# A change to a kernel

A Trainium2 kernel in Tile for eight cores. Each change is traced through the code before it is run; then its result is given, and at the end why.

## The kernel

This version passes the check below.

~~~python
import numpy as np
import ml_dtypes
import concourse.tile as tile
from concourse import mybir
from concourse.libnrt import PhysicalAddress, get_dma_mask_from_physical, logical_to_physical_core_id
F32 = mybir.dt.float32
BF = mybir.dt.bfloat16
HF = mybir.dt.float16
ALU = mybir.AluOpType
ACT = mybir.ActivationFunctionType
AX = mybir.AxisListType
ENG = mybir.EngineType
NEG = -1e30
EPS = 1e-5
MAGIC = 1024.0
def input_shard_spec():
    ax = ("core_a", "core_b", "hbm")
    return {"x": (ax, None, None), "ctx_4096": (ax, None, None), "L0_ffn_weight": (ax, None)}
def _consts():
    bf = ml_dtypes.bfloat16
    r = np.arange(64)
    mB = np.where(r[None, :] > r[:, None], NEG, 0.0)
    slopes = 2.0 ** (-0.25 * (np.arange(32) + 1.0))
    def pad(m):
        o = np.zeros((128, m.shape[1]))
        o[:m.shape[0]] = m
        return o
    dd = np.concatenate([np.eye(64), np.eye(64)], axis=1)
    bl = np.concatenate([dd, np.ones((3, 128))])
    tl = np.concatenate([dd, np.tile(np.tile(r, 2)[None, :], (3, 1))])
    bones = np.kron(np.eye(2), np.ones((64, 64)))
    main = np.concatenate([np.eye(128), pad(mB), pad(mB.T), pad(bl), pad(tl), bones, dd.T], axis=1).astype(bf)
    def split3(v):
        v = v.astype(np.float64)
        hi = v.astype(bf)
        r1 = v - hi.astype(np.float64)
        lo = r1.astype(bf)
        return np.stack([hi, lo, (r1 - lo.astype(np.float64)).astype(bf)])
    order = [hb * 4 + j for j in range(4) for hb in range(8)]
    sB = split3((slopes[order][:, None] * r[None, :]).reshape(-1))
    sT = split3(np.repeat(slopes[order], 64))
    rows = np.concatenate([sB, sT], axis=1).astype(bf)
    return main, rows
def kernel(tc, ins, outs):
    nc = tc.nc
    V, S, G, T = nc.vector, nc.scalar, nc.gpsimd, nc.tensor
    out = outs[0]
    x_d, ctx_d = ins["x"], ins["ctx_4096"]
    wqkv_d, wo_d = ins["L0_attn_Wqkv"], ins["L0_attn_Wo"]
    w_d, bias_d, gw_d = ins["L0_ffn_weight"], ins["L0_ffn_bias"], ins["L0_ffn_gate_w"]
    ics_d, ocs_d = ins["L0_ffn_in_channel_scale"], ins["L0_ffn_out_channel_scale"]
    main_np, rows_np = _consts()
    main_d = nc.inline_tensor(main_np, name="k_main")
    rows_d = nc.inline_tensor(rows_np, name="k_rows")
    with tc.tile_pool(name="sb", bufs=1) as sb, \
         tc.tile_pool(name="ps", bufs=1, space=tile.bass.MemoryType.PSUM) as ps:
        def bank(i, shape, dt=F32):
            return ps.tile(shape, dt, tag=f"bank{i}", name=f"bank{i}")
        def st(shape, dt, name):
            return sb.tile(shape, dt, name=name)
        S.preload_act_table_set("natural_log_exp_and_others")
        def load(q, o, i):
            return q.dma_start(out=o, in_=i)
        x_sb = st([128, 1024], BF, "x_sb")
        sc = st([128, 4], BF, "sc")
        main = st([128, 704], BF, "main")
        wsh = st([128, 1024], BF, "wsh")
        wqkv = st([128, 8, 1088], BF, "wqkv")
        wo = st([128, 8, 1024], BF, "wo")
        bias = st([128, 1024], BF, "bias")
        NCH, CW = 4, 256
        ctx = [st([128, 2, 8, CW], BF, f"ctx{c}") for c in range(NCH)]
        snames = ["L0_xattn_x1_scale", "L0_xattn_x1_zp", "L0_xattn_x2_scale", "L0_xattn_x2_zp"]
        pieces = [(c, k0, b) for c in range(NCH) for k0 in (0, 4) for b in range(2)]
        def load_piece(c, k0, b):
            load(nc.sync, ctx[c][:, b, k0:k0 + 4],
                 ctx_d[b, k0 * 128:(k0 + 4) * 128, c * CW:(c + 1) * CW].rearrange("(kt p) n -> p kt n", p=128))
        load(nc.sync, x_sb[:], x_d[:, :, :].rearrange("b s d -> (b s) d"))
        load(nc.gpsimd, sc[:, 1:2], ins[snames[1]][:].partition_broadcast(128))
        for i in (2, 3, 0):
            load(nc.scalar, sc[:, i:i + 1], ins[snames[i]][:].partition_broadcast(128))
        for p in pieces:
            load_piece(*p)
        load(nc.sync, wsh[:], w_d[:, :])
        for i in range(4):
            load(nc.sync, wqkv[:, 2 * i:2 * i + 2], wqkv_d[i * 256:(i + 1) * 256, :].rearrange("(kt p) n -> p kt n", p=128))
        woS = st([128, 1024], BF, "woS")
        pid = nc.sync.partition_id()
        load(nc.sync, woS[:], wo_d[:, :].rearrange("(g blk d) n -> blk g d n", g=4, blk=8)[tile.bass.ds(pid, 1)].rearrange("a g d n -> (a g) d n"))
        wo_v = wo_d[:, :].rearrange("(g blk d) n -> g d blk n", g=4, blk=8)
        for g in range(4):
            load(nc.sync, wo[g * 32:(g + 1) * 32], wo_v[g])
        load(nc.sync, bias[:], bias_d[:].partition_broadcast(128))
        cB = st([67, 32, 64], BF, "cB")
        cT = st([67, 32, 64], BF, "cT")
        load(nc.gpsimd, main[:, 0:128], main_d[:, 0:128])
        load(nc.gpsimd, main[:, 128:704], main_d[:, 128:704])
        load(nc.gpsimd, cB[64:67].rearrange("p a b -> p (a b)"), rows_d[:, 0:2048])
        load(nc.gpsimd, cT[64:67].rearrange("p a b -> p (a b)"), rows_d[:, 2048:4096])
        gw = st([8, 1024], BF, "gw")
        load(nc.gpsimd, gw[:], gw_d[:, :])
        ics = st([8, 1024], BF, "ics")
        load(nc.gpsimd, ics[:], ics_d[:, :])
        ocs = st([8, 1024], BF, "ocs")
        load(nc.gpsimd, ocs[:], ocs_d[:, :])
        ident = main[:, 0:128]
        blh = main[0:67, 256:384]
        tlh = main[0:67, 384:512]
        bones = main[:, 512:640]
        dd = main[:, 640:704]
        epst = st([128, 1], F32, "epst")
        vs = st([128, 2, 2, 32], BF, "vs")
        scf = st([128, 4], F32, "scf")
        s1, z1, s2, z2 = (scf[:, i:i + 1] for i in range(4))
        der = st([128, 8], F32, "der")
        inv1, inv2, zm1, zm2, s12, nsz = (der[:, i:i + 1] for i in range(6))
        bn1 = st([128, 2, 6], F32, "bn1")
        bn2 = st([128, 4, 6], F32, "bn2")
        mv1 = st([128, 2], F32, "mv1")
        mv2 = st([128, 2], F32, "mv2")
        lr1 = st([128, 2], F32, "lr1")
        lr2 = st([128, 2], F32, "lr2")
        ab = st([128, 2], F32, "ab")
        qa = st([128, 1024], HF, "qa")
        q1c = st([128, 1024], HF, "q1c")
        rs = st([128, 2], F32, "rs")
        identh = st([128, 128], HF, "identh")
        q1T = st([128, 8, 128], HF, "q1T")
        xb = st([128, 1024], F32, "xb")
        x1 = st([128, 1024], F32, "x1")
        gwT = st([128, 8, 8], BF, "gwT")
        wmine = st([128, 1024], BF, "wmine")
        wall = st([128, 8, 1024], BF, "wall")
        wbmine = st([128, 16], BF, "wbmine")
        wball = st([128, 8, 16], BF, "wball")
        every = st([128, 8, 1024], BF, "every")
        mine = st([128, 1024], BF, "mine")
        xn = st([128, 1024], BF, "xn2")
        xT = st([128, 8, 128], BF, "xT2")
        dvar = st([128, 128], F32, "dvar")
        r2b = st([128, 128], F32, "r2b")
        ones32 = st([128, 128], F32, "ones32")
        wk4 = st([128, 8, 4, 32], BF, "wk4")
        qT = st([128, 8, 128], BF, "qT")
        kT = st([128, 128], BF, "kT")
        nm = st([128, 32], F32, "nm")
        dg = st([128, 4, 8, 64], BF, "dg")
        PT = st([128, 4, 8, 64], BF, "PT")
        rd = st([128, 4, 256], F32, "rd")
        aT = st([128, 8, 128], BF, "aT")
        wbf = st([128, 1], F32, "wbf")
        x1m = st([128, 1024], BF, "x1m")
        onesb = st([128, 1], BF, "onesb")
        def rstd(lr, var, **kw):
            S.activation(lr[:, 0:1], var, ACT.Ln, bias=epst[:], **kw)
            S.activation(lr[:, 1:2], lr[:, 0:1], ACT.Exp, scale=-0.5)
            return lr[:, 1:2]
        def qscale(i, eng, lo=0, hi=4):
            c, k0, b = pieces[i]
            raw = ctx[c][:, b, k0 + lo:k0 + hi]
            if eng is not S:
                eng.tensor_scalar(raw.bitcast(HF), raw, inv2, zm2, ALU.mult, ALU.add)
            else:
                S.activation(raw.bitcast(HF), raw, ACT.Identity, bias=zm2, scale=inv2)
        def qclip(i, eng, lo=0, hi=4):
            c, k0, b = pieces[i]
            qf = ctx[c][:, b, k0 + lo:k0 + hi].bitcast(HF)
            eng.tensor_scalar(qf, qf, MAGIC, MAGIC + 255.0, ALU.max, ALU.min)
        def filler(n, o):
            for _ in range(n):
                T.matmul(o, lhsT=ident, rhs=main[:, 0:256], start=True, stop=True, skip_group_check=True)
        def s1_mm(c, k0):
            for kt in range(k0, k0 + 4):
                for b in range(2):
                    T.matmul(acc[c][b * 64:(b + 1) * 64], lhsT=q1T[:, kt, b * 64:(b + 1) * 64], rhs=ctx[c][:, b, kt].bitcast(HF),
                             start=kt == 0, stop=kt == 7)
        def evac1(c):
            sl = slice(c * CW, (c + 1) * CW)
            V.scalar_tensor_tensor(x1[:, sl], acc[c][:], s12, xb[:, sl], ALU.mult, ALU.add)
        def stats1(c):
            V.bn_stats(bn2[:, c], x1[:, c * CW:(c + 1) * CW])
        with tc.manual_schedule(engines={ENG.PE, ENG.Activation, ENG.DVE}), \
             tc.collective(replica_groups=[list(range(8))], shared_outs=[wball[:], wall[:], every[:]], sems=6) as cc:
            with tc.manual_schedule(engines={ENG.Pool}):
                V.memset(epst[:], EPS)
                G.memset(onesb[:], 1.0)
                G.memset(ones32[:], 1.0)
                V.memset(vs[:], 0.0)
                V.memset(vs[0:64, 0, 1], 1.0)
                V.memset(vs[64:128, 1, 1], 1.0)
                for i in range(2):
                    V.bn_stats(bn1[:, i], x_sb[:, i * 512:(i + 1) * 512])
                V.bn_aggr(mv1[:], bn1[:])
                m1, r1 = mv1[:, 0:1], rstd(lr1, mv1[:, 1:2])
                V.tensor_copy(scf[:, 2:4], sc[:, 2:4])
                V.reciprocal(inv2, s2)
                V.tensor_scalar(zm2, z2, MAGIC, None, ALU.add)
                qscale(0, V)
                qscale(1, S)
                V.tensor_copy(scf[:, 0:2], sc[:, 0:2])
                V.reciprocal(inv1, s1)
                V.tensor_scalar(zm1, z1, MAGIC, None, ALU.add)
                qclip(0, V)
                V.tensor_tensor(ab[:, 0:1], r1, inv1, ALU.mult)
                V.tensor_tensor(s12, s1, s2, ALU.mult)
                V.scalar_tensor_tensor(ab[:, 1:2], ab[:, 0:1], m1, zm1, ALU.mult, ALU.subtract)
                V.scalar_tensor_tensor(nsz, s12, -1.0, zm2, ALU.mult, ALU.mult)
                V.tensor_scalar(qa[:], x_sb[:], ab[:, 0:1], ab[:, 1:2], ALU.mult, ALU.subtract)
                qscale(2, S)
                qscale(3, G)
                V.tensor_copy(identh[:], ident)
                V.tensor_scalar(qa[:], qa[:], MAGIC, MAGIC + 255.0, ALU.max, ALU.min)
                qclip(1, V)
                V.tensor_scalar(q1c[:], qa[:], zm1, None, ALU.subtract)
                fb = bank(7, [128, 256])
                for _ in range(21):
                    T.matmul(fb[:, 0:128], lhsT=ident, rhs=ident, start=True, stop=True, skip_group_check=True)
                qt = bank(4, [128, 8, 128], HF)
                for kt in range(8):
                    T.transpose(qt[:, kt], q1c[:, kt * 128:(kt + 1) * 128], identh[:])
                filler(4, fb[:])
                qscale(4, V)
                qclip(2, V)
                qscale(5, S)
                qscale(6, S)
                qclip(4, V)
                V.tensor_copy(q1T[:, 0:4], qt[:, 0:4])
                V.tensor_copy(q1T[:, 4:8], qt[:, 4:8])
                ones = st([128, 1], HF, "ones")
                G.memset(ones[:], 1.0)
                onef = st([128, 1], F32, "onef")
                G.memset(onef[:], 1.0)
                rsp = bank(5, [128, 1])
                acc = [bank(c, [128, CW]) for c in range(NCH)]
                qclip(3, V)
                G.tensor_copy(cB[0:64], main[0:64, 128:192].unsqueeze(1).to_broadcast([64, 32, 64]))
                qscale(7, G)
                s1_mm(0, 0)
                for kt in range(8):
                    T.matmul(rsp[:], lhsT=q1T[:, kt], rhs=ones[:], start=kt == 0, stop=kt == 7)
                filler(2, fb[:])
                qclip(5, V)
                qscale(8, V)
                V.tensor_tensor(rs[:, 1:2], rsp[:], nsz, ALU.mult)
                for c in range(4):
                    sl = slice(c * 256, c * 256 + 256)
                    G.tensor_scalar(xb[:, sl], x_sb[:, sl], onef[:], rs[:, 1:2], ALU.mult, ALU.add)
                s1_mm(0, 4)
                filler(1, fb[:])
                qscale(9, S)
                qclip(8, V)
                qclip(6, V)
                qclip(7, V)
                s1_mm(1, 0)
                filler(1, fb[:])
                qscale(10, S)
                evac1(0)
                qclip(9, V)
                stats1(0)
                s1_mm(1, 4)
                filler(2, fb[:])
                qscale(11, G)
                qscale(12, S)
                qscale(13, G)
                evac1(1)
                qclip(10, V)
                stats1(1)
                s1_mm(2, 0)
                filler(1, fb[:])
                qclip(11, V)
                s1_mm(2, 4)
                filler(3, fb[:])
                tpg = bank(6, [128, 8, 8], BF)
                for kt in range(8):
                    T.transpose(tpg[:, kt], gw[:, kt * 128:(kt + 1) * 128], ident[0:8, 0:8])
                qscale(14, S)
                S.copy(gwT[:], tpg[:])
                qclip(12, V)
                qclip(13, V)
                s1_mm(3, 0)
                qscale(15, V)
                qclip(14, V)
                qclip(15, V, 0, 2)
                qclip(15, V, 2, 4)
                evac1(2)
                stats1(2)
                s1_mm(3, 4)
                evac1(3)
                stats1(3)
                tpw = bank(7, [128, 8, 128], BF)
                for ht in range(8):
                    T.transpose(tpw[:, ht], wsh[:, ht * 128:(ht + 1) * 128], ident)
                S.activation(wmine[:, 0:1024], tpw[:].rearrange("p a b -> p (a b)"), ACT.Sign)
                G.tensor_copy(cT[0:64], main[0:64, 192:256].unsqueeze(1).to_broadcast([64, 32, 64]))
            sB = []
            def sB_const(j):
                s = bank(4 + j, [128, 8, 64])
                T.matmul(s[:], lhsT=blh, rhs=cB[:, j * 8:(j + 1) * 8], start=True, stop=False, skip_group_check=True)
                sB.append(s)
            for j in range(4):
                sB_const(j)
            V.bn_aggr(mv2[:], bn2[:])
            m2 = mv2[:, 0:1]
            V.tensor_scalar(xn[:, 0:512], x1[:, 0:512], m2, None, ALU.subtract)
            V.tensor_scalar(xn[:, 512:1024], x1[:, 512:1024], m2, None, ALU.subtract)
            V.tensor_scalar(dvar[:], ident, mv2[:, 1:2], None, ALU.mult)
            r2 = rstd(lr2, mv2[:, 1:2])
            tpa = [bank(0, [128, 4, 128], BF), bank(2, [128, 4, 128], BF)]
            varb = bank(1, [128, 128])
            def x_T(kt):
                T.transpose(tpa[kt // 4][:, kt % 4], xn[:, kt * 128:(kt + 1) * 128], ident)
            for kt in range(8):
                x_T(kt)
            V.tensor_copy(xT[:, 0:4], tpa[0][:])
            V.tensor_copy(xT[:, 4:8], tpa[1][:])
            T.matmul(varb[:], lhsT=ones32[:], rhs=dvar[:], start=True, stop=True)
            S.activation(r2b[:], varb[:], ACT.Ln, bias=epst[:])
            S.activation(r2b[:], r2b[:], ACT.Exp, scale=-0.5)
            kv = bank(1, [128, 512])
            for i in range(4):
                wk_ins = G.tensor_copy(wk4[:, 2 * i:2 * i + 2], wqkv[:, 2 * i:2 * i + 2, 1024:1056].unsqueeze(2).to_broadcast([128, 2, 4, 32]))
            qpb = [bank(2, [128, 1, 128]), bank(0, [128, 3, 128]), bank(3, [128, 4, 128])]
            qp = [(qpb[0], 0)] + [(qpb[1], i) for i in range(3)] + [(qpb[2], i) for i in range(4)]
            def kv_mm(kt):
                T.matmul(kv[:, 0:128], lhsT=wk4[:, kt].rearrange("p a b -> p (a b)"), rhs=xT[:, kt], start=kt == 0, stop=kt == 7, skip_group_check=True)
                T.matmul(kv[:, 128:160], lhsT=xT[:, kt], rhs=wqkv[:, kt, 1056:1088], start=False, stop=kt == 7, skip_group_check=True)
            def q_mm(ms, kt):
                for m in ms:
                    T.matmul(qp[m][0][:, qp[m][1]], lhsT=wqkv[:, kt, m * 128:(m + 1) * 128], rhs=xT[:, kt],
                             start=kt == 0 and qp[m][1] == 0, stop=kt == 7, skip_group_check=True)
            for kt in range(8):
                q_mm((4, 5, 6, 7), kt)
                if kt >= 2:
                    kv_mm(kt - 2)
                if kt == 5:
                    q_mm((0, 1, 2, 3), 0)
                    q_mm((0, 1, 2, 3), 1)
                    q_mm((0, 1, 2, 3), 2)
            kv_mm(6)
            kv_mm(7)
            for ms in ((1, 2, 3), (0,)):
                for kt in range(3, 8):
                    q_mm(ms, kt)
            S.activation(woS[:], woS[:], ACT.Identity, scale=-1.0 / 1024.0, accum_out=wbf[:])
            S.activation(wbmine[:], wbf[:].to_broadcast([128, 16]), ACT.Copy)
            inc = cc.remote_dma_broadcast_einops(
                wball[:], wbmine[:],
                remote_sem=cc.sems[0], repeat="R p f -> S p R f")
            cc.wait_inc(cc.sems[0], inc, acquire=[wball[:]])
            inc = cc.remote_dma_broadcast_einops(
                wall[:], wmine[:],
                remote_sem=cc.sems[5], repeat="R p f -> S p R f")
            cc.wait_inc(cc.sems[5], inc, acquire=[wall[:]])
            V.scalar_tensor_tensor(kT[:], kv[:, 0:128], 32.0 ** -0.5, r2b[:], ALU.mult, ALU.mult)
            for b in range(2):
                bp = slice(b * 64, (b + 1) * 64)
                S.activation(vs[bp, b, 0], kv[bp, 128:160], ACT.Copy, scale=r2[bp])
            for i, (h0, n) in ((2, (4, 4)), (1, (1, 3)), (0, (0, 1))):
                V.tensor_tensor(qT[:, h0:h0 + n], qpb[i][:], r2b[:].unsqueeze(1).to_broadcast([128, n, 128]), ALU.mult)
            sT = [bank(j, [128, 8, 64]) for j in range(4)]
            def sT_const(j):
                T.matmul(sT[j][:], lhsT=tlh, rhs=cT[:, j * 8:(j + 1) * 8], start=True, stop=False, skip_group_check=True)
            for hb in (4, 5, 6, 7, 1, 2, 3, 0):
                for j in range(4):
                    for b in range(2):
                        jp, bq = slice(32 * j, 32 * j + 32), slice(64 * b, 64 * b + 64)
                        T.matmul(sB[j][bq, hb], lhsT=qT[jp, hb, bq], rhs=kT[jp, bq], start=False, stop=hb == 0,
                                 skip_group_check=True, tile_position=(32 * j, 64 * b))
            for j in range(4):
                sT_const(j)
            def sT_qk(j):
                for b in range(2):
                    jp, bq = slice(32 * j, 32 * j + 32), slice(64 * b, 64 * b + 64)
                    T.matmul(sT[j][bq], lhsT=kT[jp, bq], rhs=qT[jp, :, bq], start=False, stop=False,
                             skip_group_check=True, tile_position=(32 * j, 64 * b))
            pv = [None] * 4
            def vmax(j):
                V.tensor_reduce(nm[:, j * 8:(j + 1) * 8], sB[j][:], AX.X, ALU.max, negate=True)
            def diag(j, eng, h0, n):
                if eng is S:
                    for h in range(h0, h0 + n):
                        S.activation(dg[:, j, h], dd, ACT.Copy, scale=nm[:, j * 8 + h:j * 8 + h + 1])
                    return
                eng.tensor_tensor(dg[:, j, h0:h0 + n], dd.unsqueeze(1).to_broadcast([128, n, 64]),
                                  nm[:, j * 8 + h0:j * 8 + h0 + n].unsqueeze(2).to_broadcast([128, n, 64]), ALU.mult)
            def sub_max(j):
                T.matmul(sT[j][:], lhsT=bones, rhs=dg[:, j], start=False, stop=True, skip_group_check=True)
            def exp(j):
                S.activation(PT[:, j], sT[j][:], ACT.Exp)
            def PV(j):
                if j == 0:
                    pv[j] = (pv4[:, 0:256], bank(5, [128, 256])[:])
                else:
                    t = bank((None, 6, 7, 5)[j], [128, 512])
                    pv[j] = (t[:, 0:256], t[:, 256:512])
                for i in range(2):
                    for h in range(2):
                        for b in range(2):
                            o = h * 128 + b * 64
                            for g in range(4):
                                T.matmul(pv[j][i][g * 32:(g + 1) * 32, o:o + 64], lhsT=vs[:, b, 1 - i], rhs=PT[:, j, 2 * g + h],
                                         start=True, stop=True, skip_group_check=True, tile_position=(0, 32 * g))
            def norm(j, parts=1):
                n = 256 // parts
                sls = [slice(i * n, i * n + n) for i in range(parts)]
                for sl in sls:
                    S.activation(rd[:, j, sl], pv[j][0][:, sl], ACT.Ln)
                for sl in sls:
                    S.activation(rd[:, j, sl], rd[:, j, sl], ACT.Exp, scale=-1.0)
                for i, sl in enumerate(sls):
                    o = aT[:, j:j + 5:4] if parts == 1 else aT[:, j + 4 * i:j + 4 * i + 1]
                    V.tensor_tensor(o, pv[j][1][:, sl].rearrange("p (a b) -> p a b", b=128),
                                    rd[:, j, sl].rearrange("p (a b) -> p a b", b=128), ALU.mult)
            def Wo(c, j, ii=(0, 1), hh=(0, 4)):
                for i in ii:
                    for blk in [j + h for h in hh]:
                        T.matmul(op_of[c, i], lhsT=wo[:, blk, (2 * c + i) * 128:(2 * c + i + 1) * 128], rhs=aT[:, blk],
                                 start=blk == 0 and (i == 0 or c == 3), stop=False, skip_group_check=True)
            def mean(j):
                for blk in (j, j + 4):
                    T.matmul(mo[:], lhsT=aT[:, blk], rhs=wball[:, blk, 0:1], start=blk == 0, stop=blk == 7)
            def x1_T(c, ii=(0, 1)):
                for i in ii:
                    T.matmul(op_of[c, i], lhsT=x1m[:, (2 * c + i) * 128:(2 * c + i + 1) * 128], rhs=ident,
                             start=False, stop=True, skip_group_check=True)
            vmax(0)
            diag(0, G, 0, 5)
            diag(0, S, 5, 3)
            for j in range(4):
                sT_qk(j)
            vmax(1)
            diag(1, G, 2, 4)
            diag(1, S, 6, 2)
            vmax(2)
            diag(1, V, 0, 2)
            vmax(3)
            diag(2, G, 4, 4)
            diag(2, V, 0, 4)
            diag(3, G, 3, 5)
            diag(3, V, 0, 3)
            pv4 = bank(4, [128, 512])
            def pf(n):
                for _ in range(n):
                    T.matmul(pv4[:, 264:512], lhsT=ident, rhs=main[:, 0:248], start=True, stop=True, skip_group_check=True)
            pf(1)
            sub_max(0)
            exp(0)
            pf(2)
            sub_max(1)
            exp(1)
            pf(1)
            PV(0)
            sub_max(2)
            norm(0, 2)
            exp(2)
            PV(1)
            sub_max(3)
            exp(3)
            norm(1)
            opb = [bank((4, 1, 2, 3)[c], [128, 2, 128]) for c in range(4)]
            op7 = bank(0, [128, 128])
            op_of = {(c, i): opb[c][:, i] for c in range(4) for i in range(2)}
            op_of[3, 1] = op7[:]
            Wo(0, 0, hh=(0,))
            Wo(1, 0, hh=(0,))
            Wo(0, 0, hh=(4,))
            Wo(1, 0, hh=(4,))
            PV(2)
            norm(2)
            Wo(2, 0)
            Wo(3, 0)
            PV(3)
            norm(3)
            mo = bank(6, [128, 1])
            mean(0)
            mean(1)
            for c in range(4):
                Wo(c, 1)
            mean(2)
            Wo(0, 2)
            Wo(1, 2)
            mean(3)
            cm = st([128, 1], F32, "cm")
            V.tensor_tensor(cm[:], mo[:], m2, ALU.subtract)
            for c in range(4):
                sl = slice(c * 256, c * 256 + 256)
                V.tensor_scalar(x1m[:, sl], x1[:, sl], cm[:], None, ALU.add)
            x3T = st([128, 8, 128], BF, "x3T")
            sqT = st([128, 8, 128], BF, "sqT")
            Wo(2, 2)
            Wo(0, 3)
            Wo(1, 3)
            x1_T(0)
            x1_T(1)
            Wo(2, 3)
            x1_T(2)
            for i in range(2):
                Wo(3, 2, (i,))
                Wo(3, 3, (i,))
                x1_T(3, (i,))
            lg = bank(6, [128, 8])
            ss = bank(7, [128, 1])
            def logit(c):
                for kt in (2 * c, 2 * c + 1):
                    T.matmul(lg[:], lhsT=x3T[:, kt], rhs=gwT[:, kt], start=kt == 0, stop=kt == 7)
            def sumsq(c):
                for kt in (2 * c, 2 * c + 1):
                    T.matmul(ss[:], lhsT=sqT[:, kt], rhs=onesb[:, 0:1], start=kt == 0, stop=kt == 7)
            def evac(eng, k2, src):
                (S.copy if eng is S else V.tensor_copy)(x3T[:, k2], src)
            def square(eng, k2):
                eng.tensor_tensor(sqT[:, k2], x3T[:, k2], x3T[:, k2], ALU.mult)
            evac(S, slice(0, 2), opb[0][:])
            square(G, slice(0, 2))
            evac(V, slice(2, 4), opb[1][:])
            square(V, slice(2, 4))
            evac(S, slice(4, 6), opb[2][:])
            evac(V, 6, op_of[3, 0])
            square(V, slice(4, 6))
            square(V, 6)
            S.activation(sqT[:, 7], op_of[3, 1], ACT.Square)
            evac(S, 7, op_of[3, 1])
            x2t = bank(5, [128, 8, 128], BF)
            ff = bank(4, [128, 256])
            logit(0)
            logit(1)
            filler(2, ff[:])
            logit(2)
            for c in range(4):
                sumsq(c)
            logit(3)
            for kt in range(8):
                T.transpose(x2t[:, kt], x3T[:, kt], ident)
            lr3 = st([128, 2], F32, "lr3")
            r3 = rstd(lr3, ss[:], scale=1.0 / 1024.0)
            nmx = st([128, 2], F32, "nmx")
            V.tensor_reduce(nmx[:, 0:1], lg[:], AX.X, ALU.max, negate=True)
            lgs = st([128, 8], F32, "lgs")
            V.tensor_scalar(lgs[:], lg[:], nmx[:, 0:1], None, ALU.add)
            E_ = st([128, 8], BF, "E_")
            filler(3, ff[:])
            Z = st([128, 4], F32, "Z")
            S.activation(E_[:], lgs[:], ACT.Exp, scale=r3, accum_out=Z[:, 0:1])
            x2b = st([128, 1024], BF, "x2b")
            def resid(half):
                sl = slice(half * 512, half * 512 + 512)
                V.scalar_tensor_tensor(x2b[:, sl], x2t[:, half * 4:half * 4 + 4].rearrange("p a b -> p (a b)"), cm[:], bias[:, sl],
                                       ALU.subtract, ALU.add)
            resid(0)
            rp = bank(3, [8, 128], BF)
            T.transpose(rp[:], E_[:], ident)
            filler(2, ff[:])
            ET = st([8, 128], BF, "ET")
            S.copy(ET[:], rp[:])
            V.reciprocal(Z[:, 1:2], Z[:, 0:1])
            G.tensor_scalar(Z[:, 3:4], r3, Z[:, 1:2], Z[:, 1:2], ALU.mult, ALU.mult)
            xsT = st([128, 8, 128], BF, "xsT")
            isp = [bank(0, [128, 2, 128]), bank(2, [128, 2, 128]), bank(1, [128, 4, 128])]
            for kt in (0, 1, 4, 5, 6, 7, 2, 3):
                o = isp[2][:, kt - 4] if kt >= 4 else isp[kt // 2][:, kt % 2]
                T.matmul(o, lhsT=ics[:, kt * 128:(kt + 1) * 128], rhs=ET[:], start=True, stop=True)
            isb = st([128, 4, 128], BF, "isb")
            S.copy(isb[:, 0:2], isp[2][:, 0:2])
            S.copy(isb[:, 2:4], isp[2][:, 2:4])
            for q in range(4):
                k2 = slice(2 * q, 2 * q + 2)
                V.tensor_tensor(xsT[:, k2], isp[q][:] if q < 2 else isb[:, 2 * q - 4:2 * q - 2], x3T[:, k2], ALU.mult)
            osc = st([128, 1024], F32, "osc")
            def oscale(half):
                sl = slice(half * 512, half * 512 + 512)
                osp = bank(4 if half == 0 else 3, [128, 512])
                T.matmul(osp[:], lhsT=ET[:], rhs=ocs[:, sl], start=True, stop=True)
                S.activation(osc[:, sl], osp[:], ACT.Copy, scale=Z[:, 3:4])
            oscale(0)
            tmp = st([128, 1024], BF, "tmp")
            for c in range(4):
                sl = slice(c * 256, c * 256 + 256)
                y = bank((6, 7, 0, 1)[c], [128, 2, 128])
                for kt in range(8):
                    T.matmul(y[:], lhsT=xsT[:, kt], rhs=wall[:, 2 * c:2 * c + 2, kt * 128:(kt + 1) * 128], start=kt == 0, stop=kt == 7)
                V.tensor_tensor(tmp[:, sl], y[:].rearrange("p a b -> p (a b)"), osc[:, sl], ALU.mult)
                V.tensor_tensor(mine[:, sl], tmp[:, sl], x2b[:, sl], ALU.add)
                if c == 0:
                    oscale(1)
                    resid(1)
            outv = out[:, :, :].rearrange("(r b) s d -> (b s) r d", r=8)
            for arm in tc.SwitchCoreId([ENG.Pool, ENG.SP], n=128):
                rank = arm.logical % 8
                root = PhysicalAddress.from_phys(
                    logical_to_physical_core_id(arm.logical - rank, arm.node_id_4), node_id=arm.node_id_4)
                if rank == 0:
                    cc.wait_entry_barrier(synchronizes=[every[:]])
                    for c in range(4):
                        sl = slice(c * 256, c * 256 + 256)
                        mask = 0
                        tot = 0
                        for r in range(1, 8):
                            ph = logical_to_physical_core_id(arm.logical + r, arm.node_id_4)
                            tot += bin(get_dma_mask_from_physical(ph, int(arm) % 128)).count("1")
                        if c == 0:
                            nc.sync.dma_start(out=outv[:, 0, sl], in_=mine[:, sl])
                            sl1 = slice(256, 512)
                            nc.sync.dma_start(out=outv[:, 0, sl1], in_=mine[:, sl1])
                        elif c > 1:
                            nc.sync.dma_start(out=outv[:, 0, sl], in_=mine[:, sl])
                        cc.wait_inc(cc.sems[1 + c], tot, acquire=[every[:, :, sl]])
                        nc.sync.dma_start(out=outv[:, 1:8, sl], in_=every[:, 1:8, sl])
                else:
                    m = get_dma_mask_from_physical(int(arm) % 128, root.phys)
                    for c in range(4):
                        sl = slice(c * 256, c * 256 + 256)
                        cc.remote_dma(every[:, rank, sl], mine[:, sl], remote_sem=cc.sems[1 + c],
                                      pid=root.pnc, routing_id=root.rid, dma_engine_mask=m)
~~~

## The check

Each version is built for the chip and then run in the instruction-level simulator with its race detector on. The run must end, and the outputs must be finite and agree with the reference within bounds. A version can fail by a data race, a semaphore race, a deadlock, NaN or inf, wrong values, a read of memory that it has not written, or a refusal by the build. The simulator fills memory that was never written with NaN and refuses most reads of bytes that still belong to an earlier tile. Tile gives a tile its slot at its first write; tiles of one tag take their slots in the order in which the code first writes them, while other ready work may be reordered; a deadlock over slots is found when the kernel is built.

## Change 1, to the kernel above

~~~diff
--- before.py
+++ after.py
@@ -81,28 +81,28 @@
             load(nc.scalar, sc[:, i:i + 1], ins[snames[i]][:].partition_broadcast(128))
         for p in pieces:
             load_piece(*p)
+        cB = st([67, 32, 64], BF, "cB")
+        cT = st([67, 32, 64], BF, "cT")
+        gw = st([8, 1024], BF, "gw")
+        ics = st([8, 1024], BF, "ics")
+        ocs = st([8, 1024], BF, "ocs")
+        load(nc.sync, main[:, 128:704], main_d[:, 128:704])
+        load(nc.sync, gw[:], gw_d[:, :])
+        load(nc.sync, cB[64:67].rearrange("p a b -> p (a b)"), rows_d[:, 0:2048])
         load(nc.sync, wsh[:], w_d[:, :])
         for i in range(4):
             load(nc.sync, wqkv[:, 2 * i:2 * i + 2], wqkv_d[i * 256:(i + 1) * 256, :].rearrange("(kt p) n -> p kt n", p=128))
         woS = st([128, 1024], BF, "woS")
         pid = nc.sync.partition_id()
         load(nc.sync, woS[:], wo_d[:, :].rearrange("(g blk d) n -> blk g d n", g=4, blk=8)[tile.bass.ds(pid, 1)].rearrange("a g d n -> (a g) d n"))
+        load(nc.sync, cT[64:67].rearrange("p a b -> p (a b)"), rows_d[:, 2048:4096])
+        load(nc.sync, ics[:], ics_d[:, :])
+        load(nc.sync, ocs[:], ocs_d[:, :])
         wo_v = wo_d[:, :].rearrange("(g blk d) n -> g d blk n", g=4, blk=8)
         for g in range(4):
             load(nc.sync, wo[g * 32:(g + 1) * 32], wo_v[g])
         load(nc.sync, bias[:], bias_d[:].partition_broadcast(128))
-        cB = st([67, 32, 64], BF, "cB")
-        cT = st([67, 32, 64], BF, "cT")
         load(nc.gpsimd, main[:, 0:128], main_d[:, 0:128])
-        load(nc.gpsimd, main[:, 128:704], main_d[:, 128:704])
-        load(nc.gpsimd, cB[64:67].rearrange("p a b -> p (a b)"), rows_d[:, 0:2048])
-        load(nc.gpsimd, cT[64:67].rearrange("p a b -> p (a b)"), rows_d[:, 2048:4096])
-        gw = st([8, 1024], BF, "gw")
-        load(nc.gpsimd, gw[:], gw_d[:, :])
-        ics = st([8, 1024], BF, "ics")
-        load(nc.gpsimd, ics[:], ics_d[:, :])
-        ocs = st([8, 1024], BF, "ocs")
-        load(nc.gpsimd, ocs[:], ocs_d[:, :])
         ident = main[:, 0:128]
         blh = main[0:67, 256:384]
         tlh = main[0:67, 384:512]
@@ -168,7 +168,7 @@
             eng.tensor_scalar(qf, qf, MAGIC, MAGIC + 255.0, ALU.max, ALU.min)
         def filler(n, o):
             for _ in range(n):
-                T.matmul(o, lhsT=ident, rhs=main[:, 0:256], start=True, stop=True, skip_group_check=True)
+                T.matmul(o, lhsT=ident, rhs=x_sb[:, 0:256], start=True, stop=True, skip_group_check=True)
         def s1_mm(c, k0):
             for kt in range(k0, k0 + 4):
                 for b in range(2):
@@ -233,7 +233,6 @@
                 rsp = bank(5, [128, 1])
                 acc = [bank(c, [128, CW]) for c in range(NCH)]
                 qclip(3, V)
-                G.tensor_copy(cB[0:64], main[0:64, 128:192].unsqueeze(1).to_broadcast([64, 32, 64]))
                 qscale(7, G)
                 s1_mm(0, 0)
                 for kt in range(8):
@@ -291,6 +290,7 @@
                 for ht in range(8):
                     T.transpose(tpw[:, ht], wsh[:, ht * 128:(ht + 1) * 128], ident)
                 S.activation(wmine[:, 0:1024], tpw[:].rearrange("p a b -> p (a b)"), ACT.Sign)
+                G.tensor_copy(cB[0:64], main[0:64, 128:192].unsqueeze(1).to_broadcast([64, 32, 64]))
                 G.tensor_copy(cT[0:64], main[0:64, 192:256].unsqueeze(1).to_broadcast([64, 32, 64]))
             sB = []
             def sB_const(j):
~~~

### Trace

Step 1. The hunks in order.
- Hunk 1a: the `st` calls for cB, cT, gw, ics, ocs move up, with the same names, shapes and dtypes.
- Hunk 1b: `main[:, 128:704]`, gw and `cB[64:67]` now load on nc.sync, ahead of wsh.
- Hunk 1c: `cT[64:67]`, ics and ocs load on nc.sync after woS, ahead of wo.
- Hunk 1d: the six gpsimd loads of those bytes go. `main[:, 0:128]` stays on gpsimd.
- Hunk 2: filler's rhs becomes `x_sb[:, 0:256]`. Its outputs are fb (bank 7) and ff (bank 4).
- Hunk 3: the Pool copy into `cB[0:64]` leaves its place after `qclip(3, V)`.
- Hunk 4: that copy returns after the Sign activation, just before the cT copy.

Step 2. Names and slots. Pool sb has bufs=1 and `st` passes name=, so each of these tiles has a tag of its own. The removed lines are the old creations, so each name is still created once: cB, cT, gw, ics, ocs. The set of tiles and their sizes do not change, nor does the space. No tile waits for another's slot, since none shares a tag. `main` is created before the pieces, ahead of its new load line. ident, blh, tlh, bones and dd are still views made after it.

Step 3. Coverage of the loaded bytes. main is 704 columns: 128 + 64 + 64 + 128 + 128 + 128 + 64 = 704. Gpsimd writes 0 to 127 and sync writes 128 to 703, all 128 partitions. `cB[64:67]` takes rows_d columns 0 to 2047, three rows of 32*64 = 2048. `cT[64:67]` takes 2048 to 4095. rows_np is six length-2048 pieces stacked as [3, 2048] and [3, 2048] along axis 1, giving [3, 4096]. gw, ics and ocs are [8, 1024] in full. Nothing that was loaded before is left unloaded.

Step 4. Is each moved DMA legal on sync? The Trainium skill's page on DMA says that a casting DMA must come from GpSimd, and an SP one may not change dtype. main_np and rows_np both end in `.astype(bf)`, and their tiles are BF, so those three move plainly. For gw_d, ics_d and ocs_d the DRAM dtype is not printed. The name setup_float32 raises the question whether they are fp32, with gpsimd casting them. Evidence from the same input set: x_d, wqkv_d, w_d, wo_d and bias_d all go by nc.sync into BF tiles in the passing code, and three scale inputs go by nc.scalar into sc, which is BF. Those must therefore be two-byte in DRAM. The one scale on gpsimd, snames[1], is a sibling of those on scalar, so use of gpsimd there was no sign of a cast. bias_d belongs to the same ffn group as gw_d and the channel scales. The dtype of the three is left unprinted, but the evidence points to bf16. This stays a small residual risk of a build refusal.

Step 5. Access patterns of the new sync loads. `cB[64:67].rearrange("p a b -> p (a b)")` keeps the partition in dim 0 and has a contiguous run of 2048 elements. Descriptor counts are tiny, far under 65,535 per engine. None transposes, so no crossbar hazard appears.

Step 6. Two writers of main from two queues. The byte ranges [0, 256) and [256, 1408) per partition are disjoint, so no order is needed between them. Readers: `V.tensor_copy(identh[:], ident)` and the 21 matmuls read columns 0 to 127, behind the gpsimd DMA. `pf` reads `main[:, 0:248]` and needs both; Tile derives waits from the access history of the tile, and both loads are traced ahead. The consumers of blh, tlh, bones and dd wait on the sync load in the same way. Each has its load traced earlier, so each edge is a true read-after-write.

Step 7. The filler. `lhsT=ident` is [128, 128] BF and `rhs=x_sb[:, 0:256]` is [128, 256] BF; the output is [128, 256] F32, 1 KiB, inside one bank. K = 128 on both sides. x_sb is fully loaded by the first sync DMA, all 128 partitions, before `V.bn_stats(bn1...)` reads it. First use: filler(4, fb[:]) after the transposes of q1c, itself computed from x_sb. Last use: filler(3, ff[:]) in the gate stage. Does anything overwrite x_sb in between? Its other uses are bn_stats, qa and xb inputs, all reads. The results in fb and ff are never read by a later line: bank 7 is retaken by tpw with transposes, and bank 4 by osp with start=True. Finite x gives finite sums, so no NaN comes from there. The formerly read main[:, 128:256] held NEG entries, and nothing depended on the filler's results from them.

Step 8. The moved cB copy. Pool order in the inner manual block was: memsets, qscale(3, G), ones, onef, cB copy, qscale(7, G), four xb pieces, qscale(11, G), qscale(13, G), cT copy. It is now the same without cB until after qscale(13, G), then cB, cT. First reader of cB: `sB_const(0)`, traced after the block, with `rhs=cB[:, 0:8]` over 67 partitions. It reads 0:64 from the copy and 64:67 from the DMA, both traced earlier. Last: sB_const(3) reads cB[:, 24:32], also covered. Nothing between the old place and the new one reads cB.

Step 9. Could the move close a cycle? The cB copy waits only for main's second load. That load on sync sits behind x_sb and the 16 pieces, none of which waits for an engine, since all destinations are first writes. PE reaches sB_const after s1_mm(3, 4) and the tpw transposes; these need Pool's qscale(13, G) at the latest, which precedes the cB copy. Pool's cB copy waits on no PE result. The only PE-dependent Pool items ahead of the cB copy are the xb pieces through rs, needing rsp, which PE issues before sB_const. Every edge points backward.

Step 10. Pool neighbours. The cB copy reads main[0:64, 128:192] and writes cB[0:64]; the cT copy reads main[0:64, 192:256] and writes cT[0:64]. Neither reads what the other writes, so the Q7 cores' lack of mutual order does not matter. All operands are SBUF, legal for Pool. The copies leave partitions 64 to 66 to the DMAs, so there is no overlapping write.

Step 11. gw, ics, ocs readers. tpg transposes read gw after its sync load; it is ahead of wsh in the queue. ics and ocs are read after the softmax, long behind. Tile waits on DMA completion, not issue. cT's reader sT_const waits for both halves. The woS load keeps its pid register read ahead of it. Collective semaphores and the SwitchCoreId arms are not touched.

Step 12. Weighing. No ordering, coverage or space fault is found. The riskiest new access is `load(nc.sync, gw[:], gw_d[:, :])` and its two siblings, where a cast would be refused; the `bias_d` load by sync into BF makes that unlikely. The riskiest moved write, cB[0:64], is closed by its place ahead of `for j in range(4): sB_const(j)`. The forecast is a pass.

Verdict before the run: it passes the check (chance of passing: 92 in 100).

### Result

The version passed the check.

## Why change 1 passed

A near version read memory that it had not written, or went out of bounds:

~~~text
concourse.bass_interp.WorkerFailure: Worker process crashed during simulation: 1 (exit code 1), 2 (exit code 1), 3 (exit code 1), 4 (exit code 1), 5 (exit code 1), 6 (exit code 1), 7 (exit code 1), 8 (exit code 1)
Worker 1 raised RuntimeError: Attempt to read data for sbuf tensor main_103 (id: 8) accessed memory that's uninitialized
(The other workers' errors are in this exception's `raised`, and on stderr.)
~~~

From that version to this one:

~~~diff
--- before.py
+++ after.py
@@ -87,5 +87,5 @@
         ics = st([8, 1024], BF, "ics")
         ocs = st([8, 1024], BF, "ocs")
-        load(nc.sync, main[:, 128:512], main_d[:, 128:512])
+        load(nc.sync, main[:, 128:704], main_d[:, 128:704])
         load(nc.sync, gw[:], gw_d[:, :])
         load(nc.sync, cB[64:67].rearrange("p a b -> p (a b)"), rows_d[:, 0:2048])
@@ -169,5 +169,5 @@
         def filler(n, o):
             for _ in range(n):
-                T.matmul(o, lhsT=ident, rhs=main[:, 0:256], start=True, stop=True, skip_group_check=True)
+                T.matmul(o, lhsT=ident, rhs=x_sb[:, 0:256], start=True, stop=True, skip_group_check=True)
         def s1_mm(c, k0):
             for kt in range(k0, k0 + 4):
~~~

The weak spot is the split load of `main`. Its 704 columns arrive in two parts: gpsimd writes 0 to 127, and the moved `load(nc.sync, main[:, 128:704], main_d[:, 128:704])` must bring all the rest.

The near version stopped that load at column 512. Columns 512 to 703 then had no writer, yet they hold `bones = main[:, 512:640]` and `dd = main[:, 640:704]`. `diag` multiplies by `dd`, and `sub_max` uses `lhsT=bones`. The message says that a read of `main_103` met uninitialized memory. It does not name the reader; likely it is the first `diag(0, ...)`, which is traced ahead of `sub_max(0)`.

The near version's filler operand, `main[:, 0:256]`, was fully written, so the rhs change is not what cured the fault. The rule comes from the stated check and the message: the simulator refuses most reads of bytes never written.

The cB copy keeps its order too: it moves later on Pool but is still written before `sB_const(j)`, which is its first reader.

On a chip. No chip run of this version is shown, and a pass in the simulator leaves that open.

The trace in hindsight. The forecast was right. Step 3 decided it by counting 704 columns and giving each part a writer; step 6 tied `bones` and `dd` to that load.

Three details are false. Step 7: "Last use: filler(3, ff[:])"; a `filler(2, ff[:])` follows the transpose into `rp`. It reads only `ident` and `x_sb`, like the others, so nothing changes. Step 4: "The one scale on gpsimd, snames[1]"; that entry is `L0_xattn_x1_zp`, a zero point. Step 4 also says that "three scale inputs go by nc.scalar"; the loop `for i in (2, 3, 0)` loads two scales and the zero point `L0_xattn_x2_zp`.

Step 4 also rested on DRAM dtypes that are not printed. The accepted build makes a cast in the gw, ics and ocs loads on sync unlikely. Step 12 called the gw load the riskiest; the near run shows that the column range of the `main` load was at least as exposed.

To carry over. When a load of a constant tile is moved or split, add up the column ranges of all its loads and compare them with every named view of the tile, including views first read much later.
